# A change to a kernel

A Trainium2 kernel in raw Bass. Each change is traced through the code before it is run; then its result is given, and at the end why.

## The inputs

From the reference program:

~~~python
kernel_name = 'mk_sandwich_d1_jaxref_r4_3d54b5'
_drawn_inputs = setup_inputs
def setup_inputs(seed: int=0):
    np.random.seed(seed)
    _w = jnp.asarray
    def _L0_attn_setup():
        import jax, jax.numpy as jnp
        import numpy as np
        D_M = 256
        D_K = 256
        D_V = 256
        key = jax.random.key(seed)
        k1, k2, k3 = jax.random.split(key, 3)
        t = jax.random.normal(k1, (4, 512, D_M), dtype=jnp.float32)
        W_qkv = jax.random.normal(k2, (2 * D_K + D_V, D_M), dtype=jnp.float32) * (1.0 / np.sqrt(D_M))
        b_qkv = jax.random.normal(k3, (2 * D_K + D_V,), dtype=jnp.float32) * 0.01
        return {'t': t, 'W_qkv': W_qkv, 'b_qkv': b_qkv}
    _L0_attn_in = _L0_attn_setup()
    def _L0_ffn_setup():
        import jax, jax.numpy as jnp
        import numpy as np
        DIM = 256
        HIDDEN = 768
        SCALE = 1.0 / 127.0
        def _dequant(w_int, dtype):
            return w_int.astype(dtype) * jnp.asarray(SCALE, dtype)
        key = jax.random.key(seed)
        k_x, k_g, k_u, k_d = jax.random.split(key, 4)
        x = jax.random.normal(k_x, (4, 512, DIM), dtype=jnp.float32)
        w_gate = jax.random.randint(k_g, (HIDDEN, DIM), -127, 128, dtype=jnp.int32)
        w_up = jax.random.randint(k_u, (HIDDEN, DIM), -127, 128, dtype=jnp.int32)
        w_down = jax.random.randint(k_d, (DIM, HIDDEN), -127, 128, dtype=jnp.int32)
        return {'x': x, 'w_gate': w_gate, 'w_up': w_up, 'w_down': w_down}
    _L0_ffn_in = _L0_ffn_setup()
    _d = {'L0_attn_t': _L0_attn_in['t'], 'L0_attn_W_qkv': _L0_attn_in['W_qkv'], 'L0_attn_b_qkv': _L0_attn_in['b_qkv'], 'L0_ffn_w_gate': _L0_ffn_in['w_gate'], 'L0_ffn_w_up': _L0_ffn_in['w_up'], 'L0_ffn_w_down': _L0_ffn_in['w_down']}
    _x0 = _d['L0_attn_t']
    _d['L0_attn_t'] = jax.random.normal(jax.random.fold_in(jax.random.key(seed), 1), (16, 1024, 256), dtype=_x0.dtype)
    del _x0
    return _d
def setup_inputs(seed=0):
    import zlib
    import numpy as np
    out = dict(_drawn_inputs(seed))
    spreads = {}
    factors = {}
    for name, (base, spread) in spreads.items():
        noise = np.random.default_rng([zlib.crc32(name.encode()), seed]).standard_normal(out[name].shape)
        drawn = base * np.exp(spread * noise) if base else spread * noise
        out[name] = jnp.asarray(drawn.astype(out[name].dtype))
    for name, factor in factors.items():
        out[name] = (out[name] * factor).astype(out[name].dtype)
    return out
~~~

## The kernel

This version passes the check below. Parts that the changes do not touch are left out, as marked.

~~~python
import concourse.bass as bass
from concourse import mybir
from contextlib import ExitStack
import math
B, N, D, F = 16, 1024, 256, 768
NT = N // 128
NC = F // 128
EPS = 1e-5
SCALE = 1.0 / 127.0
XS = 2.0 ** 11
LNP = 15.0 * math.log(2.0)
OS = 2.0 ** -25
# ... lines 13 to 20 stand in the diff
        self.known = dict(known or {})
        self.told = {}
    def wait_ge(self, sem, value):
        if value > self.known.get(sem.name, 0):
            self.engine.wait_ge(sem, value)
            self.known[sem.name] = value
    def tick(self, sem):
        self.told[sem.name] = self.told.get(sem.name, 0) + 1
        return self.told[sem.name]
def sandwich(nc, x_d, wqkv_d, b_d, wg_d, wu_d, wd_d, out_d):
# ... lines 31 to 37 left out
    with ctx:
        def sb(name, shape, dt=f32):
            return ctx.enter_context(nc.sbuf_tensor(name, shape, dt))
        def two(name, shape, dt=f16, n=2):
            return [sb(f"{name}{i}", shape, dt) for i in range(n)]
        X = two("X", [128, 4, D], f32, 4)
        xs = sb("xs", [128, NT, D])
        xh, xl = two("xh", [128, NT, D]), two("xl", [128, NT, D])
        xTh, xTl = two("xTh", [128, NT, 2, 128]), two("xTl", [128, NT, 2, 128])
        zTh, zTl = sb("zTh", [128, 2, N], f16), sb("zTl", [128, 2, N], f16)
        zw = sb("zw", [128, 2, 512])
        P = sb("P", [128, 2, N])
# ... lines 50 to 58 left out
        Ah, Al = sb("Ah", [128, 2, D], f16), sb("Al", [128, 2, D], f16)
# ... lines 60 to 65 left out
        bvb = sb("bvb", [128, D])
        one1 = sb("one1", [1, 128])
        mhalf = sb("mhalf", [128, NT])
        ident = sb("ident", [128, 128])
        flag = sb("flag", [1, 4], i32)
        am = sb("am", [128, 9])
        rq, rk, bqa = sb("rq", [128, 2]), sb("rk", [128, 2]), sb("bqa", [128, 2])
        size, pow2 = sb("size", [128, 2]), sb("pow2", [128, 2])
        ax = sb("ax", [1, 6])
# ... lines 75 to 81 left out
        st1, mv1, rs1 = sb("st1", [128, NT, 6]), sb("mv1", [128, NT, 2]), sb("rs1", [128, NT])
        st2, mv2, rs2 = sb("st2", [128, 4, 6]), sb("mv2", [128, 4, 2]), sb("rs2", [128, 4])
        st3, mv3, rs3 = sb("st3", [128, 4, 6]), sb("mv3", [128, 4, 2]), sb("rs3", [128, 4])
        nb1, nb3 = sb("nb1", [128, NT]), sb("nb3", [128, 4])
# ... lines 86 to 88 left out
        ps = ctx.enter_context(nc.psum_tensor("S", [128, 8, 512], f32))
        TB = [ps[:, 4 + k, :] for k in range(2)]
        OB = [ps[:, 6 + k, :] for k in range(2)]
        def sem(name):
            return ctx.enter_context(nc.semaphore(name))
        def sems(name, n):
            return [sem(f"{name}{i}") for i in range(n)]
        bias_in, wqk_in, wv_in = sem("bias_in"), sem("wqk_in"), sem("wv_in")
# ... lines 97 to 111 stand in the diff
        fin_done = sems("fin_done", 2)
        v_step, w_lo = sem("v_step"), sem("w_lo")
        bq_copied, max_ready, pw_ready = sem("bq_copied"), sem("max_ready"), sem("pw_ready")
        sA_ready, attn_scaled, bias_ready, eps2_ready = sem("sA_ready"), sem("attn_scaled"), sem("bias_ready"), sem("eps2_ready")
        cb_ready = sem("cb_ready")
# ... lines 117 to 123 stand in the diff
        ft_done, dst_pair = sems("ft_done", 2), sems("dst_pair", 2)
        const_done, g_step = sem("const_done"), sem("g_step")
        nb1_done, xn_pool, xl_done, zl_done, pl_done = (sem(n) for n in ("nb1_done", "xn_pool", "xl_done", "zl_done", "pl_done"))
        rs2_done, c2_done, nb3_done, yl_done, hl_done = (sem(n) for n in ("rs2_done", "c2_done", "nb3_done", "yl_done", "hl_done"))
        rs4_done, c4_done = sems("rs4_done", 2), sems("c4_done", 2)
# ... lines 129 to 132 left out
        def cols(bank, n=128):
            return bank.rearrange("p (a b) -> p a b", b=n)
# ... lines 135 to 141 stand in the diff
        ones = flat(PTh[0]).bitcast(f32)[:, 0:128]
        stage = ((half_words(X[0], 1536), half_words(X[1], 1536)), (half_words(X[2], 1536), half_words(X[3], 1536)),
                 (half_words(hf, 3072)[:, 0:1536], half_words(hf, 3072)[:, 1536:3072]))
        def on_vector(i, chosen):
            return sum(c < i for c in chosen)
# ... lines 147 to 158 left out
            else:
                e.wait_ge(hl_done, (NC - len(HL_ON_VECTOR)) * n + c - on_vector(c, HL_ON_VECTOR) + 1)
# ... lines 161 to 170 stand in the diff
            elif b > 0:
                e.wait_ge(xl_done, 2 * b + g - 1)
        def zl_wait(e, b, g, dj):
            if b == 0:
                e.wait_ge(zl0_done, 2 * g + dj + 1)
            elif b > 0:
                e.wait_ge(zl_done, 4 * (b - 1) + 2 * g + dj + 1)
        def pv_wait(e, b, g):
            e.wait_ge(pv_done[1], 2 * b + g + 1)
            e.wait_ge(pv_done[3], 2 * b + g + 1)
# ... lines 181 to 204 stand in the diff
            if b < 2:
                s.wait_ge(ffn_turned[b], 32)
            s.engine.dma_start(X[k][:, :, :], x_d[b, :, :].rearrange("(p t) d -> p t d", t=NT)[:, 4 * g:4 * g + 4, :]
                               ).then_inc(X_in[k], 16)
        def turn_p(s, b, i, low):
            g, c, m = i // 4, i % 4, 8 * b + i
            src, dst = ((Ph, PTh[g]), (Pl, PTl[g]))[low]
# ... lines 212 to 217 left out
        def turn_y(s, b, g, low):
            src, dst = ((yh, yTh[g]), (yl, yTl[g]))[low]
# ... lines 220 to 233 left out
        def turn_v(s, low):
            s.wait_ge(w_lo if low else w_hi, 2)
            s.engine.dma_start_transpose((Vl if low else Vh)[:, :, :, :].rearrange("p a b n -> p (a b) n"),
                                         fv[:, 512 * low:512 * low + 512]).then_inc(v_turned, 16)
# ... lines 238 to 250 left out
        def inv_std(p, rs, var, eps, mul=None):
# ... lines 252 to 254 left out
            p.wait_ge(const_done, 3)
            return p.engine.tensor_tensor(out=rs, in0=rs, in1=mhalf[:, 0:rs.shape[1]], op=ALU.pow)
        def neg_mean(p, nb, mean, rs):
            p.engine.tensor_tensor(out=nb, in0=mean, in1=rs, op=ALU.mult).then_inc(g_step, 1)
            p.wait_ge(g_step, p.tick(g_step))
            return p.engine.tensor_scalar(nb, nb, scalar1=-1.0, scalar2=None, op0=ALU.mult)
# ... lines 261 to 285 stand in the diff
            p.wait_ge(S_done, 16 * (b - 1) + 8 * (g + 1))
            for dj in range(2):
                p.wait_ge(zw_done, 4 * b + 2 * g + dj + 1)
                p.wait_ge(zh_done, 4 * b + 2 * g + dj + 1)
                p.engine.tensor_tensor(out=zTl[:, dj, g * 512:(g + 1) * 512], in0=zw[:, dj, :],
                                       in1=zTh[:, dj, g * 512:(g + 1) * 512], op=ALU.subtract
# ... lines 292 to 330 left out
        def d_norm(p, b, g, pair):
# ... lines 332 to 338 left out
            p.engine.tensor_tensor(out=c4[:, 0, pr], in0=mv4[:, pr, 0], in1=rs4[:, pr], op=ALU.mult).then_inc(g_step, 1)
            p.wait_ge(g_step, p.tick(g_step))
            p.wait_ge(c2_done, n + 1)
# ... lines 342 to 349 stand in the diff
            a.engine.activation(Ah[:, :, :], pa, ACT.Copy, scale=sA).then_inc(w_hi, 1)
        def V_high(a):
            a.wait_ge(wv_in, 16)
            a.wait_ge(attn_scaled, 3)
            a.engine.activation(fv[:, 0:512], wq_s[:, 4:6, :], ACT.Copy, scale=sV).then_inc(w_hi, 1)
# ... lines 355 to 366 stand in the diff
                a.engine.activation(xs[:, t, :], xs[:, t, :], ACT.Identity, bias=nb1[:, t:t + 1], scale=rs1[:, t:t + 1]
# ... lines 368 to 376 stand in the diff
            for dj in range(2):
                a.wait_ge(z_done, 4 * b + 2 * g + dj + 1)
                a.engine.activation(zTh[:, dj, g * 512:(g + 1) * 512], ps[:, bank + dj, :], ACT.Identity,
                                    bias=cb[:, dj:dj + 1], scale=ZS).then_inc(zh_done, 1)
        def exp(a, b, i, bank):
# ... lines 382 to 386 left out
            a.engine.activation(P[:, m % 2, :], ps[:, bank:bank + 2, :].rearrange("p a n -> p (a n)"), ACT.Exp,
                                bias=nmx[:, c:c + 1], scale=sS, accum_out=rsum[:, b % 2, i:i + 1]).then_inc(exp_done, 1)
        def p_high(a, b, i):
            m = 8 * b + i
            a.wait_ge(exp_done, m + 1)
            a.wait_ge(p_turned[m % 3], 32 * (m // 3))
            a.engine.activation(Ph[:, m % 3, :], P[:, m % 2, :], ACT.Copy).then_inc(ph_done, 1)
        def o_high(a, b, g, dh):
            n = 2 * b + g
            a.wait_ge(pv_done[2 * dh + 1], n + 1)
            a.wait_ge(Y_done, n)
            a.engine.activation(oTh[:, dh, :], OB[dh], ACT.Copy, scale=OS).then_inc(oh_done[dh], 1)
# ... lines 399 to 423 left out
        def add_bias(a, b, g, pair):
# ... lines 425 to 427 left out
            for j, t in enumerate((2 * pair, 2 * pair + 1)):
                a.wait_ge(ft_done[pair], 2 * n + j + 1)
                done = a.engine.activation(X[k][:, t, :], X[k][:, t, :], ACT.Identity, bias=c4[:, 1 + n % 2, t:t + 1])
            done.then_inc(fin_done[pair], 1)
        def scaled(v, dst, src, k):
            return v.engine.tensor_scalar(dst, src, scalar1=k, scalar2=None, op0=ALU.mult)
        def abs_max(v, n, src):
            return v.engine.tensor_reduce(am[:, n:n + 1], src, axis=AX.XY if len(src.shape) == 3 else AX.X, op=ALU.max,
                                          apply_absolute_value=True)
# ... lines 437 to 443 left out
        def row_sizes(v):
            v.wait_ge(wqk_in, 16)
            for dst, c in ((rq, 0), (rk, 2)):
                v.engine.tensor_reduce(dst[:, :], wq_s[:, c:c + 2, :], axis=AX.X, op=ALU.max, apply_absolute_value=True
                                       ).then_inc(v_step, 1)
                v.tick(v_step)
            v.wait_ge(v_step, v.told[v_step.name])
# ... lines 451 to 462 stand in the diff
            v.engine.tensor_scalar(pow2[:, n:n + 1].bitcast(i32), size[:, n:n + 1].bitcast(i32), scalar1=0x7F800000, scalar2=None,
                                   op0=ALU.bitwise_and).then_inc(v_step, 1)
# ... lines 465 to 484 stand in the diff
            v.engine.reciprocal(down_, up).then_inc(pw_ready, 1)
        def scale_A(v):
            scaled(v, sA, size[:, 0:1], 2.0 ** 14).then_inc(sA_ready, 1)
        def A_low(v):
            v.wait_ge(A_ready, 1)
            v.wait_ge(sA_ready, 1)
            v.wait_ge(w_hi, 1)
            v.engine.scalar_tensor_tensor(out=Al[:, :, :], in0=pa, scalar=sA, in1=Ah[:, :, :], op0=ALU.mult, op1=ALU.subtract
                                          ).then_inc(w_lo, 1)
        def c_scales(v):
            for dst, src, k in ((sC, size[:, 0:1], 2.0 ** 5), (sS, pow2[:, 0:1], 2.0 ** -20)):
                scaled(v, dst, src, k).then_inc(v_step, 1)
# ... lines 497 to 511 stand in the diff
                                          op0=ALU.mult, op1=ALU.subtract).then_inc(w_lo, 1)
        def ffn_max(v, n):
            v.wait_ge(ffn_in[n], 16)
# ... lines 515 to 521 stand in the diff
                scaled(v, dst, src, k).then_inc(ffn_scaled, 1)
            v.wait_ge(ffn_scaled, 6)
            v.engine.tensor_reduce(ax[0:1, 5:6], ax[0:1, 2:5], axis=AX.X, op=ALU.max).then_inc(v_step, 1)
            v.wait_ge(v_step, v.tick(v_step))
            v.engine.tensor_scalar(flag[0:1, 0:1], ax[0:1, 5:6], scalar1=2.0 ** 11, scalar2=None, op0=ALU.is_gt
                                   ).then_inc(flag_ready, 1)
            for n in (1, 2):
                v.engine.scalar_tensor_tensor(out=sc2[:, 5:6], in0=sc2[:, 5:6], scalar=2.0 ** -6, in1=sc2[:, n:n + 1],
                                              op0=ALU.mult, op1=ALU.mult).then_inc(v_step, 1)
                v.wait_ge(v_step, v.tick(v_step))
            v.engine.tensor_tensor(out=sc2[:, 5:6], in0=sc2[:, 5:6], in1=sc2[:, 5:6], op=ALU.mult).then_inc(sc2_ready, 1)
        def ffn_low(v, n):
            v.wait_ge(w_hi, 3 + n)
            v.engine.scalar_tensor_tensor(out=stage[n][1], in0=raw[n], scalar=sc2[:, n:n + 1], in1=stage[n][0],
# ... lines 536 to 542 stand in the diff
            for t, n in zip(ts, first):
                v.wait_ge(st_done, n)
                v.engine.bn_aggr(mv1[:, t, :], st1[:, t, :]).then_inc(xst_done, 1)
        def x_stats(v, b, g):
            ts = range(4 * g, 4 * g + 4)
            v.wait_ge(xs_in[g], 16 * (b + g))
            v.wait_ge(nb1_done, 2 * (b - 1) + g + 1)
            for t in ts:
                v.engine.bn_stats(st1[:, t, :], xs[:, t, :]).then_inc(st_done, 1)
            first = [v.tick(st_done) for t in ts]
            for t, n in zip(ts, first):
                v.wait_ge(st_done, n)
                v.engine.bn_aggr(mv1[:, t, :], st1[:, t, :]).then_inc(xst_done, 1)
        def z_float(v, b, g, bank):
            for dj in range(2):
                v.wait_ge(zh_done, 4 * b + 2 * g + dj + 1)
                v.wait_ge(z_done, 4 * b + 2 * g + dj + 1)
                zl_wait(v, b if g else b - 1, 1 - g, dj)
                v.engine.tensor_scalar(zw[:, dj, :], ps[:, bank + dj, :], scalar1=ZS, scalar2=cb[:, dj:dj + 1],
                                       op0=ALU.mult, op1=ALU.add).then_inc(zw_done, 1)
# ... lines 563 to 576 left out
        def o_low(v, b, g, dh):
            n = 2 * b + g
            v.wait_ge(oh_done[dh], n + 1)
            v.wait_ge(pv_done[2 * dh + 1], n + 1)
            v.wait_ge(Y_done, n)
            v.engine.scalar_tensor_tensor(out=oTl[:, dh, :], in0=OB[dh], scalar=OS, in1=oTh[:, dh, :], op0=ALU.mult,
                                          op1=ALU.subtract).then_inc(ol_done[dh], 1)
# ... lines 584 to 648 left out
        def passes(t, out, terms, start=True, stop=True):
            for i, (s, m) in enumerate(terms):
                done = t.engine.matmul(out, s, m, start=(start and i == 0), stop=(stop and i == len(terms) - 1))
            return done
        def pairs(*operands):
            return [term for sh, sl, mh, ml in operands for term in ((sh, mh), (sh, ml), (sl, mh))]
        def biases(t):
            t.wait_ge(bias_in, 16)
            t.wait_ge(const_done, 3)
# ... lines 658 to 664 stand in the diff
            for _ in range(n):
                t.engine.matmul(ps[:, bank, 0:256], words[:, 0:128], words[:, :], start=True, stop=True)
        def c_product(t):
            t.wait_ge(wqk_in, 16)
            t.wait_ge(bq_copied, 1)
            for dj in range(2):
                for c in range(2):
                    done = t.engine.matmul(pc_[:, dj:dj + 1], wq_s[:, 2 + c, dj * 128:(dj + 1) * 128], bq[:, c:c + 1],
# ... lines 673 to 694 stand in the diff
                t.wait_ge(*free)
            for c in range(c0, c1):
                done = t.engine.matmul(bank[0:1, (c - c0) * 128:(c - c0 + 1) * 128], am[:, c:c + 1], ident[:, :],
                                       start=True, stop=True)
            done.then_inc(max_turned, 1)
        def spread_powers(t, c0, c1, bank, turn):
            n = c1 - c0
# ... lines 702 to 732 stand in the diff
                js = slice(dj * 128, (dj + 1) * 128)
# ... lines 734 to 763 stand in the diff
                ks = slice(4 * half, 4 * half + 4)
                passes(t, cols(ps[:, bank + half, :]), pairs(*(
                    (zTh[:, dj, qs], zTl[:, dj, qs], xTh[k][:, ks, dj, :], xTl[k][:, ks, dj, :]) for dj in range(2)))
                ).then_inc(S_done, 1)
        def attend(t, b, g, u, free=None):
# ... lines 769 to 799 left out
        def down(t, b, g, pair, free, three):
            n = 2 * b + g
            for j in range(2):
                i = 2 * pair + j
                for cs in ((0, 1, 2), (3, 4, 5)):
# ... lines 805 to 809 left out
                    done = passes(t, cols(d_tile(i)), [
                        (h[g][:, c, i * 128:(i + 1) * 128], w[:, :, c, :]) for c in cs
                        for h, w in ((hTh, Wh), (hTl, Wh), *(((hTh, Wl),) if three else ()))], cs[0] == 0, cs[2] == 5)
            done.then_inc(dn_done[pair], 1)
        block = ctx.enter_context(nc.Block())
        @block.sync
# ... lines 816 to 836 stand in the diff
            turn_p(s, 0, 1, 1)
            turn_x(s, 1, 0, 0)
            turn_x(s, 1, 0, 1)
# ... lines 840 to 849 left out
            turn_p(s, 0, 5, 0)
# ... lines 851 to 856 stand in the diff
            turn_p(s, 0, 7, 1)
# ... lines 858 to 995 left out
        def _(engine):
            p = Lane(engine)
# ... lines 998 to 1004 stand in the diff
            x_hat_pool(p, 1, 1)
            x_low(p, 1, 0)
            p_low(p, 0, 2)
            p_low(p, 0, 3)
            x_low(p, 1, 1)
# ... lines 1010 to 1146 left out
            d_norm(p, 15, 1, 1)
            d_norm(p, 15, 1, 0)
# ... lines 1149 to 1161 stand in the diff
            p_high(a, 0, 1)
            x_hat(a, 1, 0)
            x_high(a, 1, 0)
# ... lines 1165 to 1171 left out
            exp(a, 0, 5, 6)
            z_high(a, 1, 0, 2)
# ... lines 1174 to 1187 stand in the diff
            p_high(a, 1, 1)
            x_hat(a, 2, 0)
# ... lines 1190 to 1455 left out
        def _(engine):
            v = Lane(engine)
# ... lines 1458 to 1478 stand in the diff
            row_max(v, 0, 1, 6)
            z_float(v, 0, 1, 2)
            row_max(v, 0, 2, 0)
# ... lines 1482 to 1487 stand in the diff
            row_inverse(v, 0, 0)
            row_max(v, 0, 4, 4)
# ... lines 1490 to 1506 stand in the diff
            z_float(v, 1, 1, 0)
# ... lines 1508 to 1915 left out
        @block.tensor
# ... lines 1917 to 1948 stand in the diff
            attend(t, 0, 1, 0, (ol_done[0], 1))
            score(t, 1, 2, 0, (zw_done, 7), (zw_done, 8))
            attend(t, 0, 1, 2, (ol_done[1], 1))
            score(t, 1, 3, 2, (exp_done, 10), (exp_done, 10))
# ... lines 1953 to 1983 left out
~~~

## The check

Each version is built for the chip and then run in the instruction-level simulator with its race detector on. The run must end, and the outputs must be finite and agree with the reference within bounds. A version can fail by a data race, a semaphore race, a deadlock, NaN or inf, wrong values, a read of memory that it has not written, or a refusal by the build. The simulator fills memory that was never written with NaN and refuses most reads of bytes that still belong to an earlier tile.

## Change 1, to the kernel above

~~~diff
--- before.py
+++ after.py
@@ -13,8 +13,9 @@
 ZS = 2.0 ** -20
 PL_ON_VECTOR = (1, 4)
 HL_ON_VECTOR = (2, 5)
-XN_ON_VECTOR = ((0, 0),)
-XN_ON_POOL = ((0, 1), (1, 1), (2, 1))
+X0_ON_SCALAR = (0, 1, 2, 3, 6, 7)
+X0_ON_VECTOR = (4, 5)
+XN_ON_POOL = ((1, 1), (2, 1))
 class Lane:
     def __init__(self, engine, known=None):
         self.engine = engine
@@ -97,15 +98,17 @@
         ffn_in = sems("ffn_in", 3)
         v_turned, ffn_turned = sem("v_turned"), sems("ffn_turned", 3)
         xs_in, x_turned, X_in = sems("xs_in", 2), sems("x_turned", 2), sems("X_in", 4)
-        x0_turned, x0_in = sems("x0_turned", 2), sems("x0_in", 2)
+        x0_in = sems("x0_in", 2)
         p_turned, y_turned, stored = sems("p_turned", 3), sem("y_turned"), sems("stored", 4)
         bq_ready, bv_ready, c_ready, A_ready = sem("bq_ready"), sem("bv_ready"), sem("c_ready"), sem("A_ready")
+        x0_turned = sem("x0_turned")
         max_turned, powers_out = sem("max_turned"), sem("powers_out")
-        bound_out = sems("bound_out", 2)
+        bound_out = sem("bound_out")
         z_done, S_done, Y_done = sem("z_done"), sem("S_done"), sem("Y_done")
         pv_done, dn_done = sems("pv_done", 4), sems("dn_done", 2)
         gate_done, up_done = sem("gate_done"), sem("up_done")
         w_hi = sem("w_hi")
+        x0_scalar, xTh0_done = sem("x0_scalar"), sem("xTh0_done")
         xn_done, xh_done, zh_done, exp_done, ph_done = (sem(n) for n in ("xn_done", "xh_done", "zh_done", "exp_done", "ph_done"))
         oh_done = sems("oh_done", 2)
         yn_done, yh_done, silu_done, hh_done = (sem(n) for n in ("yn_done", "yh_done", "silu_done", "hh_done"))
@@ -117,7 +120,7 @@
         ffn_scaled, sc2_ready, flag_ready = sem("ffn_scaled"), sem("sc2_ready"), sem("flag_ready")
         st_done, xst_done, yst_done, x1st_done, dst_done = (sem(n) for n in ("st_done", "xst_done", "yst_done", "x1st_done", "dst_done"))
         xl0_done, zw_done, zl0_done = sem("xl0_done"), sem("zw_done"), sem("zl0_done")
-        xn_vector, row_size = sem("xn_vector"), sems("row_size", 2)
+        x0_vector, xTl0_done, row_size = sem("x0_vector"), sem("xTl0_done"), sem("row_size")
         max_done, nmx_done, pl_vector, rinv_done = sem("max_done"), sem("nmx_done"), sem("pl_vector"), sem("rinv_done")
         ol_done = sems("ol_done", 2)
         y_done, x1_done, hmul_done, hl_vector = sem("y_done"), sem("x1_done"), sem("hmul_done"), sem("hl_vector")
@@ -135,7 +138,7 @@
         wq_s = flat(hTh[0]).bitcast(f32).rearrange("p (c d) -> p c d", d=D)
         raw = [flat(t).bitcast(i32) for t in (hTl[0], hTh[1], hTl[1])]
         b1 = flat(ft)[0:1, 0:3 * D]
-        pa = ps[:, 2:4, 0:D]
+        pa = ps[:, 1, :].rearrange("p (a d) -> p a d", d=D)
         pb_, pc_ = OB[0], OB[1]
         sA, sC, sS, sV, eps2, iV_ = (sc1[:, n:n + 1] for n in range(6))
         fv = half_words(yn, 1024)
@@ -161,10 +164,11 @@
         def xn_wait(e, b, g):
             if (b, g) in XN_ON_POOL:
                 e.wait_ge(xn_pool, 4 * XN_ON_POOL.index((b, g)) + 4)
-            elif (b, g) in XN_ON_VECTOR:
-                e.wait_ge(xn_vector, 4)
             else:
-                e.wait_ge(xn_done, 4 * (2 * b + g + 1 - sum(k < (b, g) for k in XN_ON_POOL + XN_ON_VECTOR)))
+                e.wait_ge(xn_done, 4 * (2 * b + g - 1 - sum(k < (b, g) for k in XN_ON_POOL)))
+        def x0_wait(e, t):
+            e.wait_ge(x0_scalar, sum(c <= t for c in X0_ON_SCALAR))
+            e.wait_ge(x0_vector, sum(c <= t for c in X0_ON_VECTOR))
         def xl_wait(e, b, g):
             if b == 0:
                 e.wait_ge(xl0_done, g + 1)
@@ -181,24 +185,23 @@
         def load_first(s, part):
             ts = slice(2 * part, 2 * part + 2)
             s.engine.dma_start(xs[:, ts, :], x_d[0, :, :].rearrange("(p t) d -> p t d", t=NT)[:, ts, :]).then_inc(x0_in[part], 16)
-        def load_rows(s, c0, c1, done):
-            rows = wqkv_d.rearrange("(c p) d -> p c d", p=128)
-            s.engine.dma_start(wq_s[:, c0:c1, :], rows[:, c0:c1, :]).then_inc(done, 16)
         def load_x(s, b, g):
-            xl_wait(s, b - 1, g)
+            if b == 1:
+                x0_wait(s, 4 * g + 3)
+            else:
+                xl_wait(s, b - 1, g)
             s.engine.dma_start(xs[:, 4 * g:4 * g + 4, :],
                                x_d[b, :, :].rearrange("(p t) d -> p t d", t=NT)[:, 4 * g:4 * g + 4, :]).then_inc(xs_in[g], 16)
         def turn_x(s, b, g, low):
             k, gs = b % 2, slice(4 * g, 4 * g + 4)
             src, dst = ((xh, xTh), (xl, xTl))[low]
-            done = x_turned[g] if b or low else x0_turned[g]
             if low:
                 xl_wait(s, b, g)
             else:
                 s.wait_ge(xh_done, 2 * b + g + 1)
             s.wait_ge(S_done, 16 * (b - 1))
             s.engine.dma_start_transpose(dst[k][:, gs, :, :].rearrange("p t d n -> p (t d) n"),
-                                         src[k][:, gs, :].rearrange("p t d -> p (t d)")).then_inc(done, 16)
+                                         src[k][:, gs, :].rearrange("p t d -> p (t d)")).then_inc(x_turned[g], 16)
         def reload(s, b, g):
             k = (2 * b + g) % 4
             s.wait_ge(stored[k], 32 * (b // 2))
@@ -261,25 +264,29 @@
         def x_norm(p, b, g):
             gs = slice(4 * g, 4 * g + 4)
             p.wait_ge(xst_done, 4 * (2 * b + g + 1))
-            if b:
+            if b == 1:
+                x0_wait(p, 4 * g + 3)
+            elif b > 1:
                 xn_wait(p, b - 1, g)
-                p.wait_ge(xh_done, 2 * b + g - 1)
             inv_std(p, rs1[:, gs], mv1[:, gs, 1], EPS, XS ** -2).then_inc(g_step, 1)
             p.wait_ge(g_step, p.tick(g_step))
             neg_mean(p, nb1[:, gs], mv1[:, gs, 0], rs1[:, gs]).then_inc(nb1_done, 1)
-        def x_hat_at(b, t):
-            return xs[:, t, :] if b else P[:, t // 4, (t % 4) * D:(t % 4) * D + D]
+        def x_hat_first(t):
+            return X[2 + t // 4][:, t % 4, :]
         def x_hat_pool(p, b, g):
             p.wait_ge(nb1_done, 2 * b + g + 1)
             for t in range(4 * g, 4 * g + 4):
-                p.engine.tensor_scalar(x_hat_at(b, t), xs[:, t, :], scalar1=rs1[:, t:t + 1], scalar2=nb1[:, t:t + 1],
+                p.engine.tensor_scalar(xs[:, t, :], xs[:, t, :], scalar1=rs1[:, t:t + 1], scalar2=nb1[:, t:t + 1],
                                        op0=ALU.mult, op1=ALU.add).then_inc(xn_pool, 1)
         def x_low(p, b, g):
             k, gs = b % 2, slice(4 * g, 4 * g + 4)
             p.wait_ge(xh_done, 2 * b + g + 1)
-            xn_wait(p, b, g)
+            if b:
+                xn_wait(p, b, g)
+            else:
+                x0_wait(p, 4 * g + 3)
             pv_wait(p, b - 2, 1)
-            src = xs[:, gs, :] if b else P[:, g, :].rearrange("p (t d) -> p t d", d=D)
+            src = xs[:, gs, :] if b else X[2 + g][:, :, :]
             p.engine.tensor_tensor(out=xl[k][:, gs, :], in0=src, in1=xh[k][:, gs, :], op=ALU.subtract
                                    ).then_inc(xl_done if b else xl0_done, 1)
         def z_low(p, b, g):
@@ -342,8 +349,12 @@
             p.wait_ge(fin_done[pair], n - 1)
             p.engine.tensor_tensor(out=c4[:, 1 + n % 2, pr], in0=c2[:, s, pr], in1=c4[:, 0, pr], op=ALU.subtract
                                    ).then_inc(c4_done[pair], 1)
-        def load_bias(a):
+        def load_weights(a):
             a.engine.dma_start(b1, b_d.rearrange("(a n) -> a n", a=1)).then_inc(bias_in, 16)
+            load_first(a, 1)
+            rows = wqkv_d.rearrange("(c p) d -> p c d", p=128)
+            a.engine.dma_start(wq_s[:, 0:4, :], rows[:, 0:4, :]).then_inc(wqk_in, 16)
+            a.engine.dma_start(wq_s[:, 4:6, :], rows[:, 4:6, :]).then_inc(wv_in, 16)
         def A_high(a):
             a.wait_ge(A_ready, 1)
             a.wait_ge(sA_ready, 1)
@@ -355,12 +366,17 @@
         def ffn_high(a, n):
             a.wait_ge(ffn_scaled, 6)
             a.wait_ge(ffn_in[n], 16)
+            if n == 1:
+                a.wait_ge(xl0_done, 2)
             a.engine.activation(stage[n][0], raw[n], ACT.Copy, scale=sc2[:, n:n + 1]).then_inc(w_hi, 1)
-        def x_first_high(a, g):
-            a.wait_ge(nb1_done, g + 1)
-            for t in range(4 * g, 4 * g + 4):
-                done = a.engine.activation(xh[0][:, t, :], xs[:, t, :], ACT.Identity, bias=nb1[:, t:t + 1], scale=rs1[:, t:t + 1])
-            done.then_inc(xh_done, 1)
+        def x_first_scalar(a, *tiles):
+            a.wait_ge(nb1_done, tiles[-1] // 4 + 1)
+            for t in tiles:
+                a.engine.activation(x_hat_first(t), xs[:, t, :], ACT.Identity, bias=nb1[:, t:t + 1], scale=rs1[:, t:t + 1]
+                                    ).then_inc(x0_scalar, 1)
+        def xT_first_high(a, g, bank, di):
+            a.wait_ge(x0_turned, 2 * g + di + 1)
+            a.engine.activation(xTh[0][:, 4 * g:4 * g + 4, di, :], cols(ps[:, bank + di, :]), ACT.Copy).then_inc(xTh0_done, 1)
         def x_hat(a, b, g):
             a.wait_ge(nb1_done, 2 * b + g + 1)
             for t in range(4 * g, 4 * g + 4):
@@ -368,9 +384,12 @@
                                     ).then_inc(xn_done, 1)
         def x_high(a, b, g):
             gs = slice(4 * g, 4 * g + 4)
-            xn_wait(a, b, g)
+            if b:
+                xn_wait(a, b, g)
+            else:
+                x0_wait(a, 4 * g + 3)
             pv_wait(a, b - 2, 1)
-            a.engine.activation(xh[b % 2][:, gs, :], xs[:, gs, :], ACT.Copy).then_inc(xh_done, 1)
+            a.engine.activation(xh[b % 2][:, gs, :], xs[:, gs, :] if b else X[2 + g][:, :, :], ACT.Copy).then_inc(xh_done, 1)
         def z_high(a, b, g, bank):
             a.wait_ge(cb_ready, 1)
             a.wait_ge(S_done, 16 * (b - 1) + 8 * (g + 1))
@@ -451,12 +470,12 @@
             v.engine.scalar_tensor_tensor(out=rq[:, :], in0=bqa[:, :], scalar=2.0 ** -10, in1=rq[:, :], op0=ALU.mult, op1=ALU.add
                                           ).then_inc(v_step, 1)
             v.wait_ge(v_step, v.tick(v_step))
-            v.engine.tensor_tensor(out=rq[:, :], in0=rq[:, :], in1=rk[:, :], op=ALU.mult).then_inc(row_size[0], 1)
-        def V_row_sizes(v):
+            v.engine.tensor_tensor(out=rq[:, :], in0=rq[:, :], in1=rk[:, :], op=ALU.mult).then_inc(row_size, 1)
+        def V_max(v):
             v.wait_ge(wv_in, 16)
-            abs_max(v, 1, wq_s[:, 4:6, :]).then_inc(row_size[1], 1)
-        def bound(v, n):
-            v.wait_ge(bound_out[n], 1)
+            abs_max(v, 1, wq_s[:, 4:6, :]).then_inc(max_ready, 1)
+        def bound(v, n=0):
+            v.wait_ge(bound_out, 1)
             v.engine.tensor_scalar(size[:, n:n + 1], pb_[:, 8 + n:9 + n], scalar1=2.0 ** -100, scalar2=None, op0=ALU.max
                                    ).then_inc(v_step, 1)
             v.wait_ge(v_step, v.tick(v_step))
@@ -465,20 +484,29 @@
             v.wait_ge(v_step, v.tick(v_step))
             v.engine.reciprocal(size[:, n:n + 1], pow2[:, n:n + 1]).then_inc(v_step, 1)
             v.wait_ge(v_step, v.tick(v_step))
-        def x_hat_vector(v, b, g):
-            v.wait_ge(nb1_done, 2 * b + g + 1)
-            for t in range(4 * g, 4 * g + 4):
-                v.engine.tensor_scalar(x_hat_at(b, t), xs[:, t, :], scalar1=rs1[:, t:t + 1], scalar2=nb1[:, t:t + 1],
-                                       op0=ALU.mult, op1=ALU.add).then_inc(xn_vector, 1)
-        def powers(v, c0, c1, bank, floor, turn):
+        def x_first_vector(v, *tiles):
+            v.wait_ge(nb1_done, tiles[-1] // 4 + 1)
+            for t in tiles:
+                v.engine.tensor_scalar(x_hat_first(t), xs[:, t, :], scalar1=rs1[:, t:t + 1], scalar2=nb1[:, t:t + 1],
+                                       op0=ALU.mult, op1=ALU.add).then_inc(x0_vector, 1)
+        def xT_first_low(v, g, bank, di):
+            v.wait_ge(x0_turned, 2 * g + di + 1)
+            v.wait_ge(xTh0_done, 2 * g + di + 1)
+            v.engine.scalar_tensor_tensor(out=xTl[0][:, 4 * g:4 * g + 4, di, :], in0=cols(ps[:, bank + di, :]), scalar=1.0,
+                                          in1=xTh[0][:, 4 * g:4 * g + 4, di, :], op0=ALU.mult, op1=ALU.subtract
+                                          ).then_inc(xTl0_done, 1)
+        def powers(v, c0, c1, bank, floors, turn):
             n = c1 - c0
             up, down_ = pw[0:1, 2 * c0:2 * c0 + n], pw[0:1, 2 * c0 + n:2 * c0 + 2 * n]
             v.wait_ge(max_turned, turn)
             v.engine.tensor_reduce(ax[0:1, c0:c1], bank[0:1, 0:n * 128].rearrange("p (a n) -> p a n", n=128),
                                    axis=AX.X, op=ALU.max).then_inc(v_step, 1)
             v.wait_ge(v_step, v.tick(v_step))
-            v.engine.tensor_scalar(ax[0:1, c0:c1], ax[0:1, c0:c1], scalar1=floor, scalar2=None, op0=ALU.max).then_inc(v_step, 1)
-            v.wait_ge(v_step, v.tick(v_step))
+            for a0, a1, floor in floors:
+                v.engine.tensor_scalar(ax[0:1, a0:a1], ax[0:1, a0:a1], scalar1=floor, scalar2=None, op0=ALU.max
+                                       ).then_inc(v_step, 1)
+                v.tick(v_step)
+            v.wait_ge(v_step, v.told[v_step.name])
             v.engine.tensor_scalar(up.bitcast(i32), ax[0:1, c0:c1].bitcast(i32), scalar1=0x7F800000, scalar2=None,
                                    op0=ALU.bitwise_and).then_inc(v_step, 1)
             v.wait_ge(v_step, v.tick(v_step))
@@ -497,15 +525,16 @@
                 v.tick(v_step)
             v.wait_ge(v_step, v.told[v_step.name])
             v.wait_ge(c_ready, 1)
-            v.wait_ge(bv_ready, 1)
             scaled(v, cb[:, :], pc_[:, 0:2], sC).then_inc(cb_ready, 1)
         def V_scales(v):
-            iV = size[:, 1:2]
+            v.wait_ge(powers_out, 1)
+            iV = OB[1][:, 388:389]
             for dst, k in ((sV, 2.0 ** 14), (iV_, 1.0), (eps2, EPS ** 0.5)):
                 scaled(v, dst, iV, k).then_inc(attn_scaled, 1)
             v.wait_ge(attn_scaled, 3)
             v.engine.tensor_tensor(out=eps2, in0=eps2, in1=eps2, op=ALU.mult).then_inc(eps2_ready, 1)
-            scaled(v, bvb[:, :], pc_[:, 256:512], iV_).then_inc(bias_ready, 1)
+            v.wait_ge(bv_ready, 1)
+            scaled(v, bvb[:, :], OB[1][:, 0:256], iV_).then_inc(bias_ready, 1)
         def V_low(v):
             v.wait_ge(w_hi, 2)
             v.engine.scalar_tensor_tensor(out=fv[:, 512:1024], in0=wq_s[:, 4:6, :], scalar=sV, in1=fv[:, 0:512],
@@ -515,7 +544,7 @@
             abs_max(v, 2 + n, raw[n]).then_inc(max_ready, 1)
         def ffn_scales(v):
             v.wait_ge(powers_out, 1)
-            pG, pU, pD, iG, iU, iD = (OB[1][:, 384 + i:385 + i] for i in range(6))
+            pG, pU, pD, iG, iU, iD = (OB[1][:, 384 + i:385 + i] for i in (1, 2, 3, 5, 6, 7))
             for dst, src, k in ((sc2[:, 0:1], iG, 2.0 ** 6), (sc2[:, 1:2], iU, 2.0 ** 6), (sc2[:, 2:3], iD, 2.0 ** 6),
                                 (sc2[:, 3:4], pG, SCALE * 2.0 ** -17), (sc2[:, 4:5], iG, 2.0 ** -13),
                                 (sc2[:, 5:6], iG, 2.0 ** 10 * EPS ** 0.5 / (SCALE * SCALE))):
@@ -536,7 +565,10 @@
                                           op0=ALU.mult, op1=ALU.subtract).then_inc(w_lo, 1)
         def first_stats(v, part):
             ts = (2 * part, 2 * part + 1)
-            v.wait_ge(x0_in[part], 16)
+            if part < 2:
+                v.wait_ge(x0_in[part], 16)
+            else:
+                v.wait_ge(xs_in[1], 16)
             for t in ts:
                 v.engine.bn_stats(st1[:, t, :], xs[:, t, :]).then_inc(st_done, 1)
             first = [v.tick(st_done) for t in ts]
@@ -658,7 +690,17 @@
             for c in range(2):
                 done = t.engine.matmul(pb_[:, c:c + 1], b1[0:1, c * 128:(c + 1) * 128], one1[0:1, 0:1], start=True, stop=True)
             done.then_inc(bq_ready, 1)
-            t.engine.matmul(pc_[:, 256:512], one1[0:1, :], b1[0:1, 2 * D:3 * D], start=True, stop=True).then_inc(bv_ready, 1)
+        def x_first_turn(t, g, bank):
+            if g:
+                t.wait_ge(w_lo, 1)
+            for tile in range(4 * g, 4 * g + 4):
+                x0_wait(t, tile)
+                for di in range(2):
+                    c = (tile % 4) * 128
+                    done = t.engine.transpose(ps[:, bank + di, c:c + 128], x_hat_first(tile)[:, di * 128:(di + 1) * 128],
+                                              ident[:, :])
+                    if tile % 4 == 3:
+                        done.then_inc(x0_turned, 1)
         def keep_busy(t, n, sem, value, bank=5):
             t.wait_ge(sem, value)
             words = ident[:, :].bitcast(f16)
@@ -673,22 +715,18 @@
                                            start=(c == 0), stop=(c == 1))
             done.then_inc(c_ready, 1)
         def A_product(t):
+            t.wait_ge(wqk_in, 16)
             for di in range(2):
                 for c in range(2):
                     done = t.engine.matmul(pa[:, di, :], wq_s[:, c, di * 128:(di + 1) * 128], wq_s[:, 2 + c, :],
                                            start=(c == 0), stop=(c == 1))
             done.then_inc(A_ready, 1)
-        def sum_rows(t, n):
+        def sum_rows(t):
             t.wait_ge(const_done, 4)
-            t.wait_ge(row_size[n], 1)
-            if n:
-                t.wait_ge(sA_ready, 1)
-            out = pb_[:, 8 + n:9 + n]
-            if n:
-                t.engine.matmul(out, ones, am[:, 1:2], start=True, stop=True).then_inc(bound_out[1], 1)
-            else:
-                t.engine.matmul(out, ones, rq[:, 0:1], start=True, stop=False)
-                t.engine.matmul(out, ones, rq[:, 1:2], start=False, stop=True).then_inc(bound_out[0], 1)
+            t.wait_ge(row_size, 1)
+            out = pb_[:, 8:9]
+            t.engine.matmul(out, ones, rq[:, 0:1], start=True, stop=False)
+            t.engine.matmul(out, ones, rq[:, 1:2], start=False, stop=True).then_inc(bound_out, 1)
         def turn_max(t, c0, c1, bank, ready, free=None):
             t.wait_ge(max_ready, ready)
             if free:
@@ -702,31 +740,26 @@
             t.wait_ge(pw_ready, turn)
             t.engine.matmul(bank[:, 384:384 + 2 * n], one1[0:1, :], pw[0:1, 2 * c0:2 * c0 + 2 * n], start=True, stop=True
                             ).then_inc(powers_out, 1)
-        def first_z(t, g, bank, late):
-            high, low_x, low_A = ((Ah, xTh, 0), (Ah, xTl, 1), (Al, xTh, 2))
+            t.engine.matmul(bank[:, 0:D], one1[0:1, :], b1[0:1, 2 * D:3 * D], start=True, stop=True).then_inc(bv_ready, 1)
+        def first_z(t, g, bank):
             if g:
-                t.wait_ge(w_lo, 1)
-            kinds = (high, low_x, low_A) if late == 2 else (high, low_A, low_x)
-            for a, x, kind in kinds:
-                if kind == 0:
-                    t.wait_ge(w_hi, 1)
-                    t.wait_ge(x0_turned[g], 16)
-                elif kind == 1:
-                    t.wait_ge(x_turned[g], 16)
-                else:
-                    t.wait_ge(w_lo, 1)
-                for dj in range(2):
-                    for di in range(2):
+                t.wait_ge(zw_done, 2)
+            kinds = ((Ah, xTh), (Ah, xTl), (Al, xTh))
+            for kind, (a, x) in enumerate(kinds):
+                t.wait_ge(*((w_hi, 1), (w_hi, 1), (w_lo, 1))[kind])
+                for di in range(2):
+                    t.wait_ge(xTl0_done if kind == 1 else xTh0_done, 2 * g + di + 1)
+                    for dj in range(2):
                         done = t.engine.matmul(cols(ps[:, bank + dj, :]), a[:, di, dj * 128:(dj + 1) * 128],
                                                x[0][:, 4 * g:4 * g + 4, di, :], start=(kind == 0 and di == 0),
-                                               stop=(kind == late and di == 1))
-                    if kind == late:
-                        done.then_inc(z_done, 1)
+                                               stop=(kind == 2 and di == 1))
+                        if kind == 2 and di == 1:
+                            done.then_inc(z_done, 1)
         def project_z(t, b, g, bank, free0, free1):
             k = b % 2
             t.wait_ge(w_hi, 1)
             t.wait_ge(w_lo, 1)
-            t.wait_ge(x_turned[g], 32 * b + 16)
+            t.wait_ge(x_turned[g], 32 * b)
             for dj, free in enumerate((free0, free1)):
                 if free:
                     t.wait_ge(*free)
@@ -734,30 +767,38 @@
                 passes(t, cols(ps[:, bank + dj, :]), pairs(*(
                     (Ah[:, di, js], Al[:, di, js], xTh[k][:, 4 * g:4 * g + 4, di, :], xTl[k][:, 4 * g:4 * g + 4, di, :])
                     for di in range(2)))).then_inc(z_done, 1)
-        def first_score(t, bank):
-            t.wait_ge(zh_done, 2)
-            for g in range(2):
-                t.wait_ge(x0_turned[g], 16)
-                t.wait_ge(x_turned[g], 16)
-            for low in range(2):
-                for half in range(2):
-                    ks = slice(4 * half, 4 * half + 4)
-                    out = cols(ps[:, bank + half, :])
-                    if low:
-                        zl_wait(t, 0, 0, 1)
-                        passes(t, out, [(zTl[:, dj, 0:128], xTh[0][:, ks, dj, :]) for dj in range(2)], start=False
-                               ).then_inc(S_done, 1)
-                    else:
-                        passes(t, out, [(zTh[:, dj, 0:128], m[0][:, ks, dj, :]) for dj in range(2) for m in (xTh, xTl)], stop=False)
+        def first_scores_left(t, banks):
+            t.wait_ge(cb_ready, 1)
+            t.wait_ge(xTl0_done, 2)
+            for dj in range(2):
+                t.wait_ge(zh_done, dj + 1)
+                for i, bank in enumerate(banks):
+                    for m in (xTh, xTl):
+                        t.engine.matmul(cols(ps[:, bank, :]), zTh[:, dj, i * 128:(i + 1) * 128], m[0][:, 0:4, dj, :],
+                                        start=(dj == 0 and m is xTh), stop=False)
+            for dj in range(2):
+                zl_wait(t, 0, 0, dj)
+                for i, bank in enumerate(banks):
+                    t.engine.matmul(cols(ps[:, bank, :]), zTl[:, dj, i * 128:(i + 1) * 128], xTh[0][:, 0:4, dj, :],
+                                    start=False, stop=(dj == 1))
+        def first_scores_right(t, banks):
+            t.wait_ge(xTh0_done, 4)
+            t.wait_ge(xTl0_done, 4)
+            for i, bank in enumerate(banks):
+                qs, out = slice(i * 128, (i + 1) * 128), cols(ps[:, bank + 1, :])
+                terms = pairs(*((zTh[:, dj, qs], zTl[:, dj, qs], xTh[0][:, 4:8, dj, :], xTl[0][:, 4:8, dj, :]) for dj in range(2)))
+                t.engine.matmul(out, *terms[0], start=True, stop=False).then_inc(S_done, 1)
+                passes(t, out, terms[1:], start=False).then_inc(S_done, 1)
         def score(t, b, i, bank, free0, free1):
             g, k, qs = i // 4, b % 2, slice(i * 128, i * 128 + 128)
             t.wait_ge(zh_done, 4 * b + 2 * g + 2)
             zl_wait(t, b, g, 1)
             if b == 0:
-                t.wait_ge(x0_turned[0], 16)
-                t.wait_ge(x0_turned[1], 16)
-            t.wait_ge(x_turned[0], 32 * b + 16)
-            t.wait_ge(x_turned[1], 32 * b + 16)
+                t.wait_ge(xTh0_done, 4)
+                t.wait_ge(xTl0_done, 4)
+            else:
+                t.wait_ge(x_turned[0], 32 * b)
+                t.wait_ge(x_turned[1], 32 * b)
             for half, free in enumerate((free0, free1)):
                 if free:
                     t.wait_ge(*free)
@@ -816,21 +857,12 @@
         def _(engine):
             s = Lane(engine)
             load_first(s, 0)
-            load_first(s, 1)
             load_x(s, 0, 1)
-            load_rows(s, 0, 4, wqk_in)
-            load_rows(s, 4, 6, wv_in)
-            turn_x(s, 0, 0, 0)
-            turn_x(s, 0, 0, 1)
-            turn_x(s, 0, 1, 0)
-            turn_x(s, 0, 1, 1)
             load_x(s, 1, 0)
             load_x(s, 1, 1)
             load_ffn(s, 0)
             load_ffn(s, 1)
             load_ffn(s, 2)
-            turn_v(s, 0)
-            turn_v(s, 1)
             turn_p(s, 0, 0, 0)
             turn_p(s, 0, 0, 1)
             turn_p(s, 0, 1, 0)
@@ -851,6 +883,8 @@
             turn_p(s, 0, 5, 1)
             turn_p(s, 0, 6, 0)
             turn_p(s, 0, 6, 1)
+            turn_v(s, 0)
+            turn_v(s, 1)
             turn_ffn(s, 0, 0)
             turn_ffn(s, 0, 1)
             turn_p(s, 0, 7, 0)
@@ -998,7 +1032,8 @@
             constants(p)
             x_norm(p, 0, 0)
             x_norm(p, 0, 1)
-            x_hat_pool(p, 0, 1)
+            x_low(p, 0, 0)
+            x_low(p, 0, 1)
             x_norm(p, 1, 0)
             x_norm(p, 1, 1)
             p_low(p, 0, 0)
@@ -1149,13 +1184,18 @@
         @block.scalar
         def _(engine):
             a = Lane(engine)
-            load_bias(a)
-            x_first_high(a, 0)
-            x_first_high(a, 1)
+            load_weights(a)
+            x_first_scalar(a, 0, 1, 2, 3)
             A_high(a)
-            z_high(a, 0, 0, 0)
-            V_high(a)
+            xT_first_high(a, 0, 4, 0)
+            xT_first_high(a, 0, 4, 1)
+            x_first_scalar(a, 6, 7)
+            z_high(a, 0, 0, 2)
+            xT_first_high(a, 1, 0, 0)
+            xT_first_high(a, 1, 0, 1)
             z_high(a, 0, 1, 2)
+            x_high(a, 0, 0)
+            x_high(a, 0, 1)
             exp(a, 0, 0, 4)
             p_high(a, 0, 0)
             exp(a, 0, 1, 6)
@@ -1174,14 +1214,15 @@
             p_high(a, 0, 5)
             exp(a, 0, 6, 0)
             p_high(a, 0, 6)
+            V_high(a)
             ffn_high(a, 0)
             exp(a, 0, 7, 4)
             p_high(a, 0, 7)
             ffn_high(a, 1)
             exp(a, 1, 0, 0)
+            o_high(a, 0, 0, 0)
+            p_high(a, 1, 0)
             o_high(a, 0, 0, 1)
-            p_high(a, 1, 0)
-            o_high(a, 0, 0, 0)
             ffn_high(a, 2)
             z_high(a, 1, 1, 0)
             exp(a, 1, 1, 2)
@@ -1458,21 +1499,20 @@
             copy_bq(v)
             first_stats(v, 0)
             first_stats(v, 1)
-            x_stats(v, 0, 1)
-            x_hat_vector(v, 0, 0)
+            first_stats(v, 2)
             row_sizes(v)
-            x_low(v, 0, 0)
-            bound(v, 0)
+            bound(v)
             scale_A(v)
-            x_low(v, 0, 1)
+            first_stats(v, 3)
             A_low(v)
+            xT_first_low(v, 0, 4, 0)
+            xT_first_low(v, 0, 4, 1)
             c_scales(v)
-            V_row_sizes(v)
-            bound(v, 1)
-            V_scales(v)
-            z_float(v, 0, 0, 0)
+            x_first_vector(v, 4, 5)
+            z_float(v, 0, 0, 2)
             z_low(v, 0, 0)
-            V_low(v)
+            xT_first_low(v, 1, 0, 0)
+            xT_first_low(v, 1, 0, 1)
             x_stats(v, 1, 0)
             row_max(v, 0, 0, 4)
             x_stats(v, 1, 1)
@@ -1482,6 +1522,7 @@
             p_low(v, 0, 1)
             z_low(v, 0, 1)
             row_max(v, 0, 3, 2)
+            V_max(v)
             ffn_max(v, 0)
             ffn_max(v, 1)
             ffn_max(v, 2)
@@ -1490,17 +1531,19 @@
             row_max(v, 0, 5, 6)
             row_max(v, 0, 6, 0)
             p_low(v, 0, 4)
-            powers(v, 2, 5, OB[1], 1.0, 1)
+            z_float(v, 1, 0, 2)
+            powers(v, 1, 5, OB[1], ((1, 2, 2.0 ** -100), (2, 5, 1.0)), 1)
+            V_scales(v)
             ffn_scales(v)
-            z_float(v, 1, 0, 2)
             row_max(v, 0, 7, 4)
+            V_low(v)
             ffn_low(v, 0)
             row_inverse(v, 0, 1)
             row_max(v, 1, 0, 0)
             ffn_low(v, 1)
+            o_low(v, 0, 0, 0)
+            ffn_low(v, 2)
             o_low(v, 0, 0, 1)
-            ffn_low(v, 2)
-            o_low(v, 0, 0, 0)
             x_stats(v, 2, 0)
             row_max(v, 1, 1, 2)
             x_stats(v, 2, 1)
@@ -1917,32 +1960,33 @@
         def _(engine):
             t = Lane(engine)
             biases(t)
-            keep_busy(t, 16, const_done, 3)
+            keep_busy(t, 19, const_done, 3, 0)
+            A_product(t)
             c_product(t)
-            A_product(t)
-            sum_rows(t, 0)
-            keep_busy(t, 14, const_done, 3)
-            first_z(t, 0, 0, 2)
-            sum_rows(t, 1)
-            first_z(t, 1, 2, 1)
-            first_score(t, 4)
-            score(t, 0, 1, 6, (bias_ready, 1), (bias_ready, 1))
+            sum_rows(t)
+            keep_busy(t, 4, const_done, 3, 0)
+            x_first_turn(t, 0, 4)
+            keep_busy(t, 4, const_done, 3, 0)
+            first_z(t, 0, 2)
+            x_first_turn(t, 1, 0)
+            first_scores_left(t, (4, 6))
+            first_z(t, 1, 2)
+            first_scores_right(t, (4, 6))
             score(t, 0, 2, 0, None, None)
             score(t, 0, 3, 2, (zw_done, 3), (zw_done, 4))
             score(t, 0, 4, 4, (exp_done, 1), (exp_done, 1))
             score(t, 0, 5, 6, (exp_done, 2), (exp_done, 2))
             score(t, 0, 6, 0, (exp_done, 3), (exp_done, 3))
             project_z(t, 1, 0, 2, (exp_done, 4), (exp_done, 4))
-            keep_busy(t, 9, exp_done, 5)
-            turn_max(t, 2, 5, OB[1], 3, (exp_done, 6))
-            keep_busy(t, 10, exp_done, 5)
-            spread_powers(t, 2, 5, OB[1], 1)
             score(t, 0, 7, 4, (exp_done, 5), (exp_done, 5))
+            turn_max(t, 1, 5, OB[1], 4, (exp_done, 6))
             attend(t, 0, 0, 0, (exp_done, 6))
+            spread_powers(t, 1, 5, OB[1], 1)
+            attend(t, 0, 0, 1)
+            score(t, 1, 0, 0, (exp_done, 7), (exp_done, 7))
+            t.wait_ge(bias_ready, 1)
             attend(t, 0, 0, 2, (ffn_scaled, 6))
-            score(t, 1, 0, 0, (exp_done, 7), (exp_done, 7))
             attend(t, 0, 0, 3)
-            attend(t, 0, 0, 1)
             project_z(t, 1, 1, 0, (exp_done, 9), (exp_done, 9))
             score(t, 1, 1, 2, None, None)
             project_v(t, 0, 0, (exp_done, 8), (exp_done, 8))
~~~

### Trace

1. Hunks in order.
- Constants: batch-0 x-hat tiles 0-3, 6, 7 go to ScalarE and 4, 5 to VectorE. Pool drops (0,1).
- Semaphores: `x0_turned`, `bound_out`, `row_size` become single. `x0_scalar`, `x0_vector`, `xTh0_done`, `xTl0_done` are new.
- `pa`: banks 2-3 become bank 1, two 256-column halves.
- `xn_wait` recounted, `x0_wait` new. `load_x` for b=1 uses `x0_wait`. `turn_x` always increments `x_turned`.
- `x_norm`, `x_low`, `x_high`: batch-0 x-hat lives in `X[2]`, `X[3]`.
- `load_weights` on ScalarE. `ffn_high(1)` waits `xl0_done`. `xT_first_high/low` read banks 4-5, then 0-1.
- `V_max`, `powers` with floors, `V_scales` reads `OB[1][:, 388]` and `OB[1][:, 0:256]`, `ffn_scales` gets new columns.
- PE: the bv matmul moves into `spread_powers`. `x_first_turn`, `first_z`, `first_scores_left/right` are new or rewritten.
- The programs of all five engines are reordered.

2. Counts. `xn_wait(1,0)` = 4·(2−1−0) = 4, the first `x_hat`. (2,0) = 4·(4−1−1) = 8. `xn_pool` for (1,1) = 4. `x_turned[g]` gets 32 per batch from b=1, which matches `32 * b`. `first_stats` parts 0-3 give `xst_done` = 8, which `x_norm(0,1)` needs. Parts 2 and 3 wait `xs_in[1]` ≥ 16 from `load_x(s,0,1)`. All agree.

3. Can `xs` be reloaded too early? `load_x(1,0)` waits `x0_scalar` ≥ 4. `load_x(1,1)` waits scalar 6 and vector 2. Those readers waited `nb1_done`, which follows `bn_aggr` and so `bn_stats`. `x_norm(1,g)` overwrites `rs1`/`nb1` after the same `x0_wait`. The dropped `xh_done` wait protected `x_first_high`, which no longer exists.

4. `X[2]`, `X[3]` are also `stage[1]`. `ffn_high(1)` waits `xl0_done` ≥ 2. Each `x_low` waited `xh_done`, so the `x_high` reads are covered. The PE transposes are covered by ScalarE's earlier `x0_turned` ≥ 4. `ffn_low(1)` waits `w_hi` ≥ 4: A_high 1, V_high 2, ffn_high(0) 3, ffn_high(1) 4. That holds. Every tile is written by `x_first_scalar` or `x_first_vector` before `x0_wait(t, tile)` lets the transpose read it.

5. Bank 1. `A_product` runs di=0 (start, accumulate), then di=1. The second start clears written-bits, not data, and group 0 is already finished. `A_low` waits `w_hi` ≥ 1, so the ScalarE and VectorE reads are serial. `x_first_turn(t,1,0)` overwrites banks 0-1 after `t.wait_ge(w_lo, 1)`, which is `A_low`'s completion.

6. Transposes. Input, `ident` and output are all fp32, [128,128] into PSUM. `x0_turned` = 1 comes at tile 3, di=0, the last write to bank 4. The value 2 ends bank 5, and 3 and 4 end banks 0 and 1. `xT_first_low` waits `xTh0_done` for the same bank and has one PSUM input. No bank is shared in time.

7. `first_z(0,2)` uses banks 2-3, free now that `pa` has moved. Each dj has its own bank, starts at kind 0/di 0, and increments `z_done` in dj order. `first_z(1,2)` waits `zw_done` ≥ 2, and `z_float` had waited `zh_done`. Both readers are finished.

8. First scores. Bank 4 and bank 5 are freed by `xTl0_done` ≥ 2. Bank 6 (`pb_`, read by `bound`) and bank 7 (`pc_`, read by `c_scales`) are freed by `cb_ready`, which VectorE raises after its `v_step` waits. `S_done` gets two increments per tile, four in all. The first sits on a matmul issued after all left-half matmuls, and matmuls complete in program order. `score(0,2,0)` waits both `xT*0_done` ≥ 4 before writing banks 0-1.

9. Deadlock? Pool's `x_low(0,0)` needs `x_high`, which follows `z_high(0,1)`, which needs `first_z(1)`, which needs `xTl0_done` 4. None of these needs Pool past `x_norm(0,1)`. `z_high(0,0)` needs `cb_ready`, raised after `xT_first_low(0)`, whose ScalarE partner comes earlier. `V_high` needs `V_scales`, which follows `z_float(1,0,2)`, and `z_high(1,0,2)` precedes `V_high`. `spread_powers` follows `attend(0,0,0)`; the body of `attend` is left out. No cycle appears in the printed lines.

10. Power indices. `max_ready` = 4 is `V_max` plus three `ffn_max`. `turn_max` fills columns 0:512 of bank 7 after `exp_done` ≥ 6, which frees banks 6-7. With c0=1, n=4: up = `pw[2:6]`, down = `pw[6:10]`, the same upper end as before (7:10). Columns 384..391 hold pV, pG, pU, pD, iV, iG, iU, iD. So 388 is iV, and (1,2,3,5,6,7) is right.

11. Neighbours in `spread_powers`, with bank = `OB[1]` = bank 7:
`matmul(bank[:, 384:384 + 2 * n], ...).then_inc(powers_out, 1)`
`matmul(bank[:, 0:D], one1[0:1, :], b1[...]).then_inc(bv_ready, 1)`
`V_scales` starts with `v.wait_ge(powers_out, 1)` and then runs three `scaled(v, dst, iV, k)` that read `OB[1][:, 388:389]` on 128 partitions. `v.wait_ge(bv_ready, 1)` comes only after those reads and the `eps2` square. Does anything hold the second matmul back? No wait stands between the two matmuls. Does VectorE know of its completion? `powers_out` fires when the first matmul completes, and the second, 256 fp32 columns wide, is issued right behind it. VectorE's earlier waits all concern PE work from before `pw_ready`. The PE write to columns 0:256 and the VectorE reads of column 388 are therefore unordered, in the same bank and all four quadrants.

12. Do disjoint columns save it? The Trainium skill, "PSUM — Partial Sum Buffer", states that two engines on one bank and quadrant collide whether or not they touch the same bytes, and that guarding must be by bank rather than by address. The removed `if n: t.wait_ge(sA_ready, 1)` in `sum_rows` was such a guard: it kept a write to column 9 of bank 6 away from `bound`'s read of column 8. The new pair has no such guard. This is a bank conflict.

13. Remaining places. `ffn_scales` reads bank 7 after `bv_ready` was waited, so it is ordered. `attend(0,0,2)` follows `bias_ready` and `ffn_scaled` ≥ 6. `turn_v` waits `w_hi`/`w_lo` ≥ 2, still `V_high` and `V_low`. `sV` = 2^14 divided by the power of two below the maximum keeps scaled weights under 2^15, inside fp16. How `attend` waits for `xh[0]`/`xl[0]`, now that the batch-0 DMA transposes are gone, is in lines left out.

14. Weighing. Counts, indices and the other bank hand-overs close. The missing order in step 11 exists on every schedule and is met in batch 0. No earlier fault was found. The forecast is a data race: the bv matmul into bank 7 against `V_scales`' reads of column 388. A pass would need the detector to track bytes only rather than banks.

Verdict before the run: it fails with a data race (chance of passing: 17 in 100).

### Result

The version failed with a data race.

~~~text
PsumBankConflict: PSUM bank conflict (core 0): DVE READ(S) and the earlier PE WRITE(S) both use PSUM bank 7, partitions 0-31, and nothing orders them: the earlier instruction is PE instruction #205 and engine DVE is only synchronized with PE instructions through #204.
Prior Instruction I-11984 :  PE Matmult out=[dt.float32@S_set+3584:[[4096, 128], [1, 256]]] in=[dt.float32@ft_set+512:[[1024, 1], [1, 256]], dt.float32@one1_set:[[128, 1], [1, 128]]] start_tensor_calc=True stop_tensor_calc=True tile_size=(32, 128) tile_position=(0, 0)  update:S[bv_ready]++1
Current Instruction I-7155 : DVE TensorScalarPtr wait:S[powers_out]>=1 out=[dt.float32@sc1_set+3:[[6, 128], [1, 1]]] in=[dt.float32@S_set+3972:[[4096, 128], [1, 1]], 16384] op0=AluOpType.mult reverse0=False op1=AluOpType.bypass reverse1=False apply_transpose=False is_tensor_scalar_addr=False is_scalar_tensor_tensor=False is_tensor_tensor_scan=False negate_second_output=False  update:S[attn_scaled]++1
~~~

## Trying a fix

Step 11 found it. PE #205, the prior instruction that updates `bv_ready`, is the 256-column matmul; the current DVE read carries only `powers_out`, reaching #204. Moving the `bv_ready` wait before `V_scales`' first read orders bank 7 and covers the later `ffn_scales` too.

~~~diff
--- before.py
+++ after.py
@@ -529,4 +529,5 @@
         def V_scales(v):
             v.wait_ge(powers_out, 1)
+            v.wait_ge(bv_ready, 1)
             iV = OB[1][:, 388:389]
             for dst, k in ((sV, 2.0 ** 14), (iV_, 1.0), (eps2, EPS ** 0.5)):
@@ -534,5 +535,4 @@
             v.wait_ge(attn_scaled, 3)
             v.engine.tensor_tensor(out=eps2, in0=eps2, in1=eps2, op=ALU.mult).then_inc(eps2_ready, 1)
-            v.wait_ge(bv_ready, 1)
             scaled(v, bvb[:, :], OB[1][:, 0:256], iV_).then_inc(bias_ready, 1)
         def V_low(v):
~~~

Every VectorE read of bank 7 in `V_scales` and `ffn_scales` now follows both matmuls, and the next writer, `attend(t, 0, 0, 2)`, likely into bank 7, still waits for `bias_ready` and `ffn_scaled`. No count changes. The bv matmul has no wait between it and the powers matmul, so the earlier wait adds no cycle. What remains is a second fault that the first hid, perhaps in left-out lines; a pass is likely. Chance of passing: 85 in 100.

The patched version passed the check.

The run confirms that the earlier `bv_ready` wait removes the reported race and adds no deadlock in the simulator; the patched version was not run on a chip. It cures the fault: the column-388 reads, and the `eps2` square and `V_high` that depend on them, now also wait for the bv matmul. Issuing that matmul between the `pw_ready` wait and the powers matmul would also serve, as `powers_out` would then follow both; this was not run. The forecast's "likely into bank 7" is a guess at left-out lines.

## Why change 1 failed

The deciding rule, from the Trainium skill, "PSUM — Partial Sum Buffer": two engines must not use one bank and quadrant at once, even at disjoint columns. Before the change, the bv matmul stood in `biases`, and `c_scales` waited on `bv_ready` ahead of `V_scales`. On a chip, an overlap would raise a collision error and could return wrong read data, here the scale `sV` (not run).

The trace in hindsight. Steps 11 and 12 decided it, and both hold. Steps 9 and 13 rested on left-out lines, the body of `attend` among them, and said so. The patched version alters only `V_scales` and passes, which settles both doubts for the simulator: no deadlock, and no reported race on `xh[0]`/`xl[0]`. The failing run also settles step 14's open point: in PSUM the detector checks bank and partitions, not bytes alone.

To carry over. When a matmul is appended behind another that signals a reader, check whether it writes the same PSUM bank and quadrant that the reader touches. If so, each of the reader's accesses to that bank and quadrant must be ordered after the later matmul or before it, even when the columns are disjoint.
